# A change to a kernel

A Trainium2 kernel in Tile for eight cores. Each change is traced through the code before it is run; then its result is given, and at the end why.

## The inputs

From the reference program:

~~~python
kernel_name = 'mk_seq_postln_d1_jaxref_r4_962933'
~~~

The reference program's inputs, by name, type and shape, before any split over the cores:

~~~text
L0_attn_x: bfloat16 [1, 4096, 256]
L0_attn_Wqkv: bfloat16 [256, 768]
L0_attn_bqkv: bfloat16 [768]
L0_attn_gamma_q: bfloat16 [256]
L0_attn_beta_q: bfloat16 [256]
L0_attn_gamma_k: bfloat16 [256]
L0_attn_beta_k: bfloat16 [256]
L0_attn_Wo: bfloat16 [256, 256]
L0_attn_bo: bfloat16 [256]
L0_ffn_sg_w: bfloat16 [512, 256]
L0_ffn_su_w: bfloat16 [512, 256]
L0_ffn_sd_w: bfloat16 [256, 512]
L0_ffn_router_w: bfloat16 [8, 256]
L0_ffn_routing_bias: bfloat16 [8]
L0_ffn_wg: bfloat16 [8, 512, 256]
L0_ffn_wu: bfloat16 [8, 512, 256]
L0_ffn_wd: bfloat16 [8, 256, 512]
~~~

## The kernel

This version passes the check below.

~~~python
import ml_dtypes
import numpy as np
import concourse.bass as bass
import concourse.tile as tile
from concourse import libnrt, mybir
from concourse.dve_ops import TENSOR_MUL_SAT
BF = mybir.dt.bfloat16
F32 = mybir.dt.float32
ACTF = mybir.ActivationFunctionType
OP = mybir.AluOpType
RANKS = ("core_a", "core_b", "hbm")
P = 128
NT = 4
H = 16
D = 16
G = D + 1
WSH = 384
WEX = 3072
def input_shard_spec():
    return {
        "L0_attn_x": (None, RANKS, None),
        "L0_ffn_sg_w": (RANKS, None),
        "L0_ffn_su_w": (RANKS, None),
        "L0_ffn_sd_w": (RANKS, None),
        "L0_ffn_wg": (RANKS, None, None),
        "L0_ffn_wu": (RANKS, None, None),
        "L0_ffn_wd": (RANKS, None, None),
    }
def _const_table():
    p = np.arange(P)[:, None]
    m = np.arange(P)[None, :]
    cols = {}
    cols["ident"] = (p == m)
    cols["causal"] = (p <= m)
    cols["strict"] = (p < m)
    cols["ones"] = np.ones((P, P))
    cols["fold"] = (p % 16 == m % 16)
    cols["row0"] = (p == 0) & (m >= 0)
    cols["block"] = np.repeat((p // 16 == np.arange(8)[None, :])[:, :, None], G, 2).reshape(P, 8 * G)
    offs, parts, at = {}, [], 0
    for k, v in cols.items():
        offs[k] = (at, v.shape[1])
        at += v.shape[1]
        parts.append(np.asarray(v, np.float32))
    return np.concatenate(parts, 1).astype(ml_dtypes.bfloat16), offs
def _rank_table():
    r = np.arange(8)[:, None, None]
    p = np.arange(P)[None, :, None]
    m = np.arange(P)[None, None, :]
    return ((p % 16 == m % 16) & (p // 16 < r)).astype(ml_dtypes.bfloat16).reshape(8 * P, P)
def kernel(tc: tile.TileContext, ins: dict, outs: list) -> None:
    nc = tc.nc
    out = outs[0]
    x = ins["L0_attn_x"]
    pid = nc.partition_id()
    tab, offs = _const_table()
    ctab = nc.inline_tensor(tab, name="ctab")
    rtab = nc.inline_tensor(_rank_table(), name="rtab")
    par = np.stack([(np.arange(P) // 16) % 2 == 0, (np.arange(P) // 16) % 2 == 1], 1).astype(np.float32)
    ptab = nc.inline_tensor(par, name="ptab")
    p = np.arange(P)[:, None]
    FH = mybir.dt.float16
    i8 = nc.inline_tensor(
        np.concatenate(
            [
                np.arange(8)[None, :] + 0 * p,
                512 * np.arange(8)[None, :] + 0 * p,
                p // 16 == np.arange(8)[None, :],
                np.arange(NT)[None, :] * P + p,
            ],
            1,
        ).astype(np.float32),
        name="i8",
    )
    io = nc.inline_tensor(
        np.concatenate(
            [
                np.arange(256)[None, :] + 0 * p,
                p % 16 == np.arange(P)[None, :] % 16,
                np.arange(16)[None, :] + 0 * p,
                p == np.arange(P)[None, :] % 16,
            ],
            1,
        ).astype(np.float16),
        name="io",
    )
    V, S, T, GP = nc.vector, nc.scalar, nc.tensor, nc.gpsimd
    def values(eng, ap, lo_, hi_):
        _, v = nc.values_load_multi_w_load_instructions(
            ap,
            engines=[eng.engine],
            min_val=lo_,
            max_val=hi_,
            skip_runtime_bounds_check_because="a sum of 512 one-hot rows, floored where it is an extent",
        )
        return v
    ones = {}
    for eng, k in ((T, "pe"), (S, "act"), (V, "dve")):
        o1, o2 = eng.alloc_register(name=k + "_one"), eng.alloc_register(name=k + "_two")
        eng.reg_mov(o1, 1)
        eng.reg_mov(o2, 2)
        ones[k] = (o1, o2)
    import contextlib
    with contextlib.ExitStack() as st:
        cst = st.enter_context(tc.sbuf_pool(name="cst", bufs=1))
        xep = st.enter_context(tc.sbuf_pool(name="xep", bufs=8))
        wk = st.enter_context(tc.sbuf_pool(name="wk", bufs=2))
        psum = st.enter_context(tc.psum_pool(name="psum", bufs=1))
        def bank(i, shape, dt, name):
            return psum.tile(shape, dt, name=name, tag="bank%d" % i, offset=2048 * i)
        def ct(shape, dt, name):
            return cst.tile(shape, dt, name=name)
        xs = ct([P, NT, 256], BF, "xs")
        wqkv = ct([P, 2, 768], BF, "wqkv")
        C = ct([P, tab.shape[1]], BF, "C")
        bq = ct([P, 768], BF, "bq")
        bo = ct([P, 256], BF, "bo")
        warm = ct([P, 512], BF, "warm")
        V.memset(warm[:], 0.0)
        V.memset(bq[:], 0.0)
        V.memset(bo[:], 0.0)
        eps = ct([P, 1], F32, "eps")
        V.memset(eps[:], 1e-5)
        vaug = ct([P, NT, H, G], BF, "vaug")
        V.memset(vaug[:, :, :, D:G], 1.0)
        dummy = ct([P, 1], F32, "dummy")
        S.activation(dummy[:], eps[:], ACTF.Sqrt)
        yT = ct([P, 1536, 2], BF, "yT")
        GP.memset(yT[:], 0.0)
        yS = [ct([P, 512, 2], BF, "yS%d" % i) for i in range(2)]
        for t in yS:
            GP.memset(t[:], 0.0)
        pdum = ct([P, 8], BF, "pdum")
        GP.affine_select(pdum[:], yT[:, 0:4, :], [[1, 8]], OP.is_ge, 0.0, base=0, channel_multiplier=-1)
        xv = x[0].rearrange("(b p) c -> p b c", p=P)
        wv = ins["L0_attn_Wqkv"][:, :].rearrange("(h p) n -> p h n", p=P)
        nc.sync.dma_start(out=xs[:], in_=xv)
        nc.scalar.dma_start(out=C[:, 0:P], in_=ctab[:, 0:P])
        nc.sync.dma_start(out=wqkv[:, :, 256:768], in_=wv[:, :, 256:768])
        nc.scalar.dma_start(out=bq[0:1, :], in_=ins["L0_attn_bqkv"][:].unsqueeze(0))
        nc.scalar.dma_start(out=C[:, P:], in_=ctab[:, P:])
        nc.sync.dma_start(out=wqkv[:, :, 0:256], in_=wv[:, :, 0:256])
        wgn = ct([P, 4, 256], BF, "wgn")
        wun = ct([P, 4, 256], BF, "wun")
        wdn = ct([P, 2, 512], BF, "wdn")
        sgu = ct([P, 256], BF, "sgu")
        sdn = ct([32, 512], BF, "sdn")
        gc = ct([P, 2, 2, 2], BF, "gc")
        nc.sync.dma_start(out=sgu[0:64, :], in_=ins["L0_ffn_sg_w"][:, :])
        nc.sync.dma_start(out=sgu[64:128, :], in_=ins["L0_ffn_su_w"][:, :])
        nc.sync.dma_start(out=sdn[:], in_=ins["L0_ffn_sd_w"][:, :])
        for j, m in ((1, "k"), (0, "q")):
            for i, n in enumerate(["gamma", "beta"]):
                nc.scalar.dma_start(
                    out=gc[:, j, i, :],
                    in_=ins["L0_attn_" + n + "_" + m][:].rearrange("(h p) -> p h", p=P),
                    allow_slow_non_contiguous=True,
                )
        nc.sync.dma_start(out=wgn[:], in_=ins["L0_ffn_wg"][0].rearrange("(b p) c -> p b c", p=P))
        nc.sync.dma_start(out=wun[:], in_=ins["L0_ffn_wu"][0].rearrange("(b p) c -> p b c", p=P))
        nc.sync.dma_start(out=wdn[:], in_=ins["L0_ffn_wd"][0].rearrange("(b p) c -> p b c", p=P))
        pq = ct([P, 2], F32, "parq")
        nc.sync.dma_start(out=pq[:], in_=ptab[:, :])
        wo = ct([P, 2, 256], BF, "wo")
        nc.sync.dma_start(out=wo[:], in_=ins["L0_attn_Wo"][:, :].rearrange("(h p) n -> p h n", p=P))
        nc.sync.dma_start(out=bo[0:1, :], in_=ins["L0_attn_bo"][:].unsqueeze(0))
        rwn = ct([8, 256], BF, "rwn")
        nc.sync.dma_start(out=rwn[:], in_=ins["L0_ffn_router_w"][:, :])
        rbb = ct([P, 8], BF, "rbb")
        nc.sync.dma_start(out=rbb[:], in_=ins["L0_ffn_routing_bias"][:].partition_broadcast(P))
        rm = ct([P, P], BF, "rm")
        nc.sync.dma_start(out=rm[:], in_=rtab[bass.ds(pid * P, P), :])
        i8s = ct([P, 28], F32, "i8s")
        nc.sync.dma_start(out=i8s[:], in_=i8[:, :])
        iota8, e512, blk8, tok = i8s[:, 0:8], i8s[:, 8:16], i8s[:, 16:24], i8s[:, 24:28]
        ios = ct([P, 528], FH, "ios")
        nc.sync.dma_start(out=ios[:], in_=io[:, :])
        ioc, ifold, io16, irep = ios[:, 0:256], ios[:, 256:384], ios[:, 384:400], ios[0:16, 400:528]
        idf = ct([P, P], F32, "idf")
        def cc_(k):
            a, n = offs[k]
            return C[:, a : a + n]
        ident = cc_("ident")
        s16 = ct([16, 2 * 8 * G], BF, "s16")
        sall = ct([P, 2 * 8 * G], BF, "sall")
        wmine = ct([P, WEX], BF, "wmine")
        wall = ct([P, 8, WEX], BF, "wall")
        wshm = ct([P, WSH], BF, "wshm")
        wsh = ct([P, 8, WSH], BF, "wsh")
        ymine = ct([P, NT, 256], BF, "ymine")
        yall = ct([P, 8, NT, 256], BF, "yall")
        cc = st.enter_context(
            tc.collective(
                replica_groups=[list(range(8))],
                shared_outs=[sall[:], wsh[:], wall[:], yall[:]],
                sems=9,
            )
        )
        sem_s, sem_h = cc.sems[0:2]
        sem_w, sem_y = cc.sems[2:5], cc.sems[5:9]
        st.enter_context(
            tc.manual_schedule(
                engines={
                    mybir.EngineType.PE,
                    mybir.EngineType.Activation,
                    mybir.EngineType.DVE,
                    mybir.EngineType.Pool,
                }
            )
        )
        def heat(i, n):
            wp = bank(i, [P, 512], F32, name="warmp")
            for _ in range(n):
                T.matmul(wp[:], warm[:, 0:P], warm[:], start=True, stop=True, skip_group_check=True)
        heat(0, 7)
        xT = ct([P, 2, 512], BF, "xT")
        for hf in range(2):
            tp = bank(6 + hf, [P, 512], BF, name="tp")
            for tb in range(NT):
                T.transpose(tp[:, tb * P : (tb + 1) * P], xs[:, tb, hf * P : (hf + 1) * P], ident)
            V.tensor_copy(xT[:, hf, :], tp[:])
        V.tensor_copy(idf[:], ident)
        bs = ct([P, 2, NT, 6], F32, "bs")
        mv = ct([P, 2, NT, 2], F32, "mv")
        rs = ct([P, 2, NT], F32, "rs")
        nm = ct([P, 2, NT], F32, "nm")
        xn = ct([P, 2, NT, 256], BF, "xn")
        kn = ct([P, NT, 256], BF, "kn")
        kT = ct([P, 2, 512], BF, "kT")
        qF = ct([P, 2, 512], BF, "qF")
        qT = ct([P, 2, 2, 512], BF, "qT")
        gcf = ct([P, 2, 2, 2], F32, "gcf")
        kvs, src = [], {}
        def rstd(i):
            S.activation(rs[:, i], mv[:, i, :, 1], ACTF.Sqrt, scale=256.0 / 255.0)
            V.tensor_scalar(rs[:, i], rs[:, i], 1e-6, None, OP.add)
            V.reciprocal(rs[:, i], rs[:, i])
            V.scalar_tensor_tensor(nm[:, i], mv[:, i, :, 0], -1.0, rs[:, i], OP.mult, OP.mult)
        def stats(i, tb):
            V.bn_stats(bs[:, i, tb, :], src[i, tb])
            V.bn_aggr(mv[:, i, tb, :], bs[:, i, tb, :])
        def normed(i, tb, on_act):
            if on_act:
                S.activation(
                    xn[:, i, tb, :], src[i, tb], ACTF.Identity, bias=nm[:, i, tb : tb + 1], scale=rs[:, i, tb : tb + 1]
                )
            else:
                V.tensor_scalar(
                    xn[:, i, tb, :], src[i, tb], mv[:, i, tb, 0:1], rs[:, i, tb : tb + 1], OP.subtract, OP.mult
                )
        def flip(i, b):
            tp = bank(b, [P, 2, 512], BF, name="tpn")
            for tb in range(NT):
                for hf in range(2):
                    T.transpose(tp[:, hf, tb * P : (tb + 1) * P], xn[:, i, tb, hf * P : (hf + 1) * P], ident)
            return tp
        def square(i, hf, tp):
            S.activation(
                (qF, kT)[i][:, hf, :],
                tp[:, hf, :],
                ACTF.Square,
                bias=gcf[:, i, 1, hf : hf + 1],
                scale=gcf[:, i, 0, hf : hf + 1],
            )
        def parity(hf):
            for pr in range(2):
                V.tensor_scalar(qT[:, pr, hf, :], qF[:, hf, :], pq[:, pr : pr + 1], None, OP.mult)
        pieces = []
        for w_, base in ((wgn, 0), (wun, 1024)):
            for hf in range(2):
                pieces.append((base + hf * 512, [(w_[:, b, hf * P : (hf + 1) * P]) for b in range(4)]))
        for bb in range(2):
            pieces.append((2048 + bb * 512, [wdn[:, j, (2 * bb + i) * P : (2 * bb + i + 1) * P] for i in range(2) for j in range(2)]))
        wtps = {}
        inc_w = []
        def wflip(n, b):
            wtps[n] = bank(b, [P, 512], BF, name="wtp")
            for i, s in enumerate(pieces[n][1]):
                T.transpose(wtps[n][:, i * P : (i + 1) * P], s, ident)
        def wout(n):
            base = pieces[n][0]
            S.copy(wmine[:, base : base + 512], wtps[n][:])
        def wsend(n):
            a, b = n * 1024, (n + 1) * 1024
            inc_w.append(
                cc.remote_dma_broadcast_einops(
                    wall[:, :, a:b], wmine[:, a:b], remote_sem=sem_w[n], repeat="R p f -> S p R f"
                )
            )
        for tb in range(NT):
            ts = slice(tb * P, (tb + 1) * P)
            kv = bank(tb, [P, 512], F32, name="kv")
            kvs.append(kv)
            src[1, tb] = kv[:, 0:256]
            T.matmul(kv[:], cc_("row0"), bq[:, 256:768], start=True, stop=False)
            T.matmul(kv[:], xT[:, 0, ts], wqkv[:, 0, 256:768], start=False, stop=False)
            T.matmul(kv[:], xT[:, 1, ts], wqkv[:, 1, 256:768], start=False, stop=True)
            stats(1, tb)
            S.copy(vaug[:, tb, :, 0:D], kv[:, 256:512].rearrange("p (h g) -> p h g", h=H))
        rstd(1)
        for h2 in range(2):
            qp = bank(4 + h2, [P, 2, 256], F32, name="qp")
            for j in range(2):
                ts = slice((2 * h2 + j) * P, (2 * h2 + j + 1) * P)
                src[0, 2 * h2 + j] = qp[:, j, :]
                T.matmul(qp[:, j, :], cc_("row0"), bq[:, 0:256], start=j == 0, stop=False, skip_group_check=True)
                T.matmul(qp[:, j, :], xT[:, 0, ts], wqkv[:, 0, 0:256], start=False, stop=False, skip_group_check=True)
                T.matmul(qp[:, j, :], xT[:, 1, ts], wqkv[:, 1, 0:256], start=False, stop=True, skip_group_check=True)
        wsp = bank(7, [P, 384], BF, name="wsp")
        for i in range(2):
            T.transpose(wsp[:, i * P : (i + 1) * P], sgu[:, i * P : (i + 1) * P], ident)
        for b in range(4):
            T.transpose(wsp[:, 256 + b * 32 : 256 + (b + 1) * 32], sdn[:, b * P : (b + 1) * P], ident[0:32, 0:32])
        GP.tensor_copy(gcf[:], gc[:])
        for tb in range(NT):
            normed(1, tb, tb % 2 == 1)
        S.copy(wshm[:], wsp[:])
        inc_h = cc.remote_dma_broadcast_einops(wsh[:], wshm[:], remote_sem=sem_h, repeat="R p f -> S p R f")
        tk = flip(1, 6)
        wflip(0, 7)
        for tb in range(NT):
            stats(0, tb)
        rstd(0)
        for hf in range(2):
            square(1, hf, tk)
        for tb in range(NT):
            normed(0, tb, tb % 2 == 1)
        kb = bank(0, [P, NT, 2, P], BF, name="kb")
        for hf in range(2):
            for tb in range(NT):
                T.transpose(kb[:, tb, hf, :], kT[:, hf, tb * P : (tb + 1) * P], ident)
        tq = flip(0, 1)
        V.tensor_copy(kn[:], kb[:].rearrange("p b h c -> p b (h c)"))
        square(0, 0, tq)
        square(0, 1, tq)
        wout(0)
        kvm = ct([P, 2, 8 * G], BF, "kvm")
        blk2 = cc_("block").unsqueeze(1).to_broadcast([P, 2, 8 * G])
        def local_state(dst, t2, first, last):
            for hf in range(2):
                T.matmul(
                    dst[:, hf, :],
                    kn[:, t2, hf * P : (hf + 1) * P],
                    vaug[:, t2, hf * 8 : hf * 8 + 8, :],
                    start=first and hf == 0,
                    stop=last,
                    skip_group_check=True,
                )
        kt = bank(2, [P, 2, 8 * G], F32, name="kt")
        for tb in range(NT):
            local_state(kt, tb, tb == 0, tb == NT - 1)
        parity(0)
        V.tensor_tensor(kvm[:], kt[:], blk2, OP.mult)
        sp = bank(3, [P, 2 * 8 * G], F32, name="sp")
        T.matmul(sp[:], cc_("fold"), kvm[:], start=True, stop=True)
        parity(1)
        V.tensor_copy(s16[:], sp[0:16, :])
        inc_s = cc.remote_dma_broadcast_einops(sall[:], s16[:], remote_sem=sem_s, repeat="R f c -> S (R f) c")
        cc.wait_inc(sem_s, inc_s, acquire=[sall[:]])
        cc.wait_inc(sem_h, inc_h, acquire=[wsh[:]])
        causal4 = cc_("causal").unsqueeze(1).to_broadcast([P, 4, P])
        pTs = [ct([P, H, P], BF, "pT%d" % i) for i in range(NT)]
        kvl = ct([P, NT, 2, 8 * G], BF, "kvl")
        x1 = ct([P, NT, 256], F32, "x1")
        hi = ct([P, 512, 2], BF, "hi")
        lo = ct([P, 512, 2], BF, "lo")
        at = ct([P, NT, H, D], BF, "at")
        z = ct([P, NT, H], F32, "z")
        aT = ct([P, NT, 2, P], BF, "aT")
        lbs = ct([P, NT, 6], F32, "lbs")
        lmv = ct([P, NT, 2], F32, "lmv")
        lrs = ct([P, NT], F32, "lrs")
        lnm = ct([P, NT], F32, "lnm")
        rwT = ct([P, 2, 8], BF, "rwT")
        ACT_TILES = ((0, 2), (0, 2, 3), (0, 2), (0, 2, 3))
        def scores(tb, js):
            ts = slice(tb * P, (tb + 1) * P)
            for j in js:
                sc = bank(j, [P, 4, P], F32, name="sc")
                rows = slice(32 * j, 32 * j + 32)
                for n in range(4):
                    hf, pr = n // 2, n % 2
                    T.matmul(sc[:, n, :], kT[rows, hf, ts], qT[rows, pr, hf, ts], start=True, stop=True)
                dst = pTs[tb][:, 4 * j : 4 * j + 4, :]
                if j in ACT_TILES[tb]:
                    S.copy(dst, sc[:])
                    GP.affine_select(dst, dst, [[0, 4], [1, P]], OP.is_ge, 0.0, base=0, channel_multiplier=-1)
                else:
                    V.tensor_tensor(dst, sc[:], causal4, OP.mult)
        pres = {}
        def earlier(tb):
            pres[tb] = bank(4 + tb, [P, 2, 8 * G], F32, name="pre")
            for t2 in range(tb):
                local_state(pres[tb], t2, t2 == 0, False)
        def prefix(tb):
            T.matmul(pres[tb][:], rm[:], sall[:], start=tb == 0, stop=True, skip_group_check=True)
            V.tensor_tensor(kvl[:, tb], pres[tb][:], blk2, OP.mult)
        tail = {}
        def st1(tb):
            ts = slice(tb * P, (tb + 1) * P)
            o = bank(4 + tb, [P, H, G], F32, name="o")
            for n in range(H):
                j, hf, pr = n // 4, (n % 4) // 2, n % 2
                h = hf * 8 + 2 * j + pr
                T.matmul(o[:, h, :], pTs[tb][:, n, :], vaug[:, tb, h, :], start=n == 0, stop=False, skip_group_check=True)
            for hf in range(2):
                T.matmul(
                    o[:, hf * 8 : hf * 8 + 8, :], qF[:, hf, ts], kvl[:, tb, hf, :],
                    start=False, stop=hf == 1, skip_group_check=True,
                )
            V.tensor_scalar(z[:, tb], o[:, :, D], 1e-6, None, OP.add)
            V.reciprocal(z[:, tb], z[:, tb])
            V.tensor_tensor(at[:, tb], o[:, :, 0:D], z[:, tb].unsqueeze(2).to_broadcast([P, H, D]), OP.mult)
        def st2(tb):
            tp = bank(4 + tb, [P, 256], BF, name="atp")
            for hf in range(2):
                T.transpose(tp[:, hf * P : (hf + 1) * P], at[:, tb, hf * 8 : hf * 8 + 8, :], ident)
            S.copy(aT[:, tb], tp[:].rearrange("p (h t) -> p h t", h=2))
        def st3(tb):
            r = bank(4 + tb, [P, 256], F32, name="prj")
            tail[tb] = r
            T.matmul(r[:], cc_("row0"), bo[:], start=True, stop=False)
            T.matmul(r[:], ident, xs[:, tb, :], start=False, stop=False)
            T.matmul(r[:], aT[:, tb, 0, :], wo[:, 0, :], start=False, stop=False)
            T.matmul(r[:], aT[:, tb, 1, :], wo[:, 1, :], start=False, stop=True)
            V.bn_stats(lbs[:, tb, :], r[:])
            V.bn_aggr(lmv[:, tb, :], lbs[:, tb, :])
            S.activation(lrs[:, tb : tb + 1], lmv[:, tb, 1:2], ACTF.Sqrt, bias=eps[:])
            V.reciprocal(lrs[:, tb : tb + 1], lrs[:, tb : tb + 1])
        def st4(tb):
            r = tail[tb]
            if tb < NT - 1:
                V.scalar_tensor_tensor(
                    lnm[:, tb : tb + 1], lmv[:, tb, 0:1], -1.0, lrs[:, tb : tb + 1], OP.mult, OP.mult
                )
                S.activation(
                    x1[:, tb, :], r[:], ACTF.Identity, bias=lnm[:, tb : tb + 1], scale=lrs[:, tb : tb + 1]
                )
            else:
                S.activation(dummy[:], lrs[:, tb : tb + 1], ACTF.Sigmoid)
                V.tensor_scalar(
                    x1[:, tb, :], r[:], lmv[:, tb, 0:1], lrs[:, tb : tb + 1], OP.subtract, OP.mult
                )
        def st5(tb):
            ts = slice(tb * P, (tb + 1) * P)
            tp = bank(4 + tb, [P, 2, P], F32, name="xtp")
            for hf in range(2):
                T.transpose(tp[:, hf, :], x1[:, tb, hf * P : (hf + 1) * P], idf[:])
            hv = hi[:, ts, :].rearrange("p t h -> p h t")
            S.copy(hv, tp[:])
            V.tensor_tensor(lo[:, ts, :].rearrange("p t h -> p h t"), tp[:], hv, OP.subtract)
        def st6(tb):
            ts = slice(tb * P, (tb + 1) * P)
            for n, (s_, hf) in enumerate([(hi, 0), (hi, 1), (lo, 0), (lo, 1)]):
                T.matmul(lg[:, tb, :], s_[:, ts, hf], rwT[:, hf, :], start=n == 0, stop=n == 3)
        wflip(1, 7)
        wout(1)
        wsend(0)
        for tb in range(NT):
            earlier(tb)
        scores(0, (0, 1, 2, 3))
        scores(1, (0, 1))
        prefix(0)
        scores(1, (2, 3))
        prefix(1)
        st1(0)
        scores(2, (0, 1))
        st2(0)
        scores(2, (2, 3))
        prefix(2)
        st3(0)
        st1(1)
        scores(3, (0, 1))
        st4(0)
        st2(1)
        scores(3, (2, 3))
        prefix(3)
        st3(1)
        st1(2)
        st5(0)
        st4(1)
        st2(2)
        rtp = bank(3, [P, 16], BF, name="rtp")
        for hf in range(2):
            T.transpose(rtp[:, hf * 8 : hf * 8 + 8], rwn[:, hf * P : (hf + 1) * P], ident[0:8, 0:8])
        S.copy(rwT[:], rtp[:].rearrange("p (h e) -> p h e", h=2))
        st3(2)
        st1(3)
        st5(1)
        st4(2)
        st2(3)
        wflip(2, 1)
        wout(2)
        st3(3)
        lg = bank(0, [P, NT, 8], F32, name="lg")
        st6(0)
        st5(2)
        wflip(3, 2)
        wout(3)
        wsend(1)
        st4(3)
        st6(1)
        wflip(4, 1)
        wout(4)
        st6(2)
        st5(3)
        wflip(5, 2)
        st6(3)
        wout(5)
        wsend(2)
        wsg = ct([P, 2, 2, 8, 64], BF, "wsg")
        for hf in range(2):
            for which in range(2):
                a = hf * P + which * 64
                V.tensor_copy(wsg[:, which, hf], wsh[:, :, a : a + 64])
        hTs = pTs[0].rearrange("p (b n) t -> p b (n t)", b=4)
        sgate, sup, ssl = {}, {}, {}
        def shared_up(b):
            for which, dst in ((0, sgate), (1, sup)):
                ps = bank(((2, 3), (4, 5), (6, 7), (2, 4))[b][which], [P, 512], F32, name="sgu_ps")
                dst[b] = ps
                for hf in range(2):
                    T.matmul(ps[:], wsg[:, which, hf, 2 * b : 2 * b + 2, :], hi[:, :, hf], start=hf == 0, stop=hf == 1)
        def shared_silu(b):
            ssl[b] = wk.tile([P, 512], BF, name="sl", bufs=4)
            S.activation(ssl[b][:], sgate[b][:], ACTF.Silu)
        def shared_mul(b):
            V.tensor_tensor(hTs[:, b, :], sup[b][:], ssl[b][:], OP.mult)
        U32 = mybir.dt.uint32
        hi32 = hi[:].rearrange("p t h -> p (t h)").bitcast(U32)
        yT32 = yT[:, 0:1024, :].rearrange("p t h -> p (t h)").bitcast(U32)
        def dispatch(e):
            xe = xep.tile([P, 516, 2], BF, name="xe")
            GP.indirect_copy(
                xe[:].rearrange("p t h -> p (t h)").bitcast(U32), hi32, idx[:, e * 32 : e * 32 + 33], True
            )
            return xe
        pb = ct([P, NT, 8], F32, "pb")
        V.tensor_tensor(pb[:], lg[:], rbb[:].unsqueeze(1).to_broadcast([P, NT, 8]), OP.add)
        S.activation(pb[:], pb[:], ACTF.Sigmoid)
        S.activation(dummy[:], pb[:, 0, 0:1], ACTF.Silu)
        mx = ct([P, NT, 8], F32, "mx")
        mi = ct([P, NT, 8], mybir.dt.uint32, "mi")
        for tb in range(NT):
            V.max(mx[:, tb, :], pb[:, tb, :])
        for tb in range(NT):
            V.max_index(mi[:, tb, :], mx[:, tb, :], pb[:, tb, :])
        mif = ct([P, 2, NT], F32, "mif")
        V.tensor_copy(mif[:], mi[:, :, 0:2].rearrange("p b c -> p c b"))
        oh = ct([P, 2, NT, 8], BF, "oh")
        V.tensor_tensor(
            oh[:],
            iota8.unsqueeze(1).unsqueeze(1).to_broadcast([P, 2, NT, 8]),
            mif[:].unsqueeze(3).to_broadcast([P, 2, NT, 8]),
            OP.is_equal,
        )
        ohs = ct([P, NT, 8], BF, "ohs")
        V.tensor_tensor(ohs[:], oh[:, 0], oh[:, 1], OP.add)
        sm = ct([P, NT], F32, "sm")
        V.tensor_tensor(sm[:], mx[:, :, 0], mx[:, :, 1], OP.add)
        V.reciprocal(sm[:], sm[:])
        w2 = ct([P, 2, NT], BF, "w2")
        V.tensor_tensor(
            w2[:], mx[:, :, 0:2].rearrange("p b c -> p c b"), sm[:].unsqueeze(1).to_broadcast([P, 2, NT]), OP.mult
        )
        shared_up(0)
        shared_silu(0)
        shared_up(1)
        shared_silu(1)
        rk = bank(1, [P, NT + 1, 8], F32, name="rk")
        T.matmul(rk[:, 0:NT, :], cc_("strict"), ohs[:], start=True, stop=False, skip_group_check=True)
        for tb in range(NT):
            T.matmul(
                rk[:, tb + 1 :, :],
                cc_("ones"),
                ohs[:, tb, :].unsqueeze(1).to_broadcast([P, NT - tb, 8]),
                start=False,
                stop=tb == NT - 1,
                skip_group_check=True,
            )
        R2 = ct([P, NT, 8], F32, "R2")
        V.tensor_tensor(R2[:], rk[:, 0:NT, :], e512.unsqueeze(1).to_broadcast([P, NT, 8]), OP.add)
        cnt = ct([1, 8], mybir.dt.uint16, "cnt")
        V.tensor_scalar(cnt[:], rk[0:1, NT, :], 1.0, None, OP.max)
        pt = ct([P, 2, NT, 8], F32, "pt")
        V.tensor_tensor(pt[:], oh[:], R2[:].unsqueeze(1).to_broadcast([P, 2, NT, 8]), OP.mult)
        pos = ct([P, 8], F32, "pos")
        V.tensor_reduce(pos[:], pt[:], axis=mybir.AxisListType.X, op=OP.add)
        fi = ct([P, 8], mybir.dt.int32, "fi")
        V.tensor_scalar(fi[:], pos[:], 1.0 / 16.0, -0.46875, OP.mult, OP.add)
        fl = ct([P, 8], F32, "fl")
        V.tensor_copy(fl[:], fi[:])
        md = ct([P, 8], F32, "md")
        V.scalar_tensor_tensor(md[:], fl[:], -16.0, pos[:], OP.mult, OP.add)
        B = ct([P, 8, 256], FH, "B")
        V.tensor_scalar(B[:, 0, :], ioc, fl[:, 0:1], None, OP.is_equal)
        A0 = ct([P, 8, 16], FH, "A0")
        V.tensor_tensor(
            A0[:], io16.unsqueeze(1).to_broadcast([P, 8, 16]), md[:].unsqueeze(2).to_broadcast([P, 8, 16]), OP.is_equal
        )
        V.tensor_scalar(B[:, 1, :], ioc, fl[:, 1:2], None, OP.is_equal)
        A = ct([P, 2, NT, 16], FH, "A")
        V.tensor_tensor(
            A[:],
            A0[:].rearrange("p (c b) m -> p c b m", c=2),
            tok.unsqueeze(1).unsqueeze(3).to_broadcast([P, 2, NT, 16]),
            OP.mult,
        )
        for i in range(2, 8):
            V.tensor_scalar(B[:, i, :], ioc, fl[:, i : i + 1], None, OP.is_equal)
        shared_up(2)
        shared_silu(2)
        ip = bank(0, [16, 256], F32, name="ip")
        for i in range(8):
            T.matmul(ip[:], A[:, i // NT, i % NT, :], B[:, i, :], start=i == 0, stop=i == 7)
        i16 = ct([16, 256], FH, "i16")
        V.tensor_copy(i16[:], ip[:])
        iq = bank(1, [P, 256], F32, name="iq")
        T.matmul(iq[:], irep, i16[:], start=True, stop=True)
        idx = ct([P, 257], mybir.dt.uint16, "idx")
        GP.memset(idx[:], 0)
        V.tensor_copy(idx[:, 0:256], iq[:])
        xes = [dispatch(e) for e in range(8)]
        shared_up(3)
        shared_silu(3)
        wB = ct([P, 2, 512, 2], BF, "wB")
        wrows = []
        for c in range(2):
            wp = bank((6, 0)[c], [P, 512], F32, name="wp")
            for tb in range(NT):
                T.matmul(
                    wp[:, tb * P : (tb + 1) * P], w2[:, c, tb : tb + 1].to_broadcast([P, P]), ident, start=True, stop=True
                )
            wrow = wk.tile([P, 512], BF, name="wrow")
            S.copy(wrow[:], wp[:])
            wrows.append(wrow)
        for i in range(3):
            cc.wait_inc(sem_w[i], inc_w[i], acquire=[wall[:, :, i * 1024 : (i + 1) * 1024]])
        regs = {}
        def extents(eng, k):
            ns = values(eng, cnt[0:1, 0:8], 1, 512)
            o1, o2 = ones[k]
            for e in range(0, 8, 2):
                r = [eng.shape_register(2 * e + i) for i in range(4)]
                full = lambda a, n: [(a, n), (o1, o1), (o1, o1), (o1, o1)]
                eng.move_shape(r, [full(o1, ns[e]), full(o2, ns[e]), full(o1, ns[e + 1]), full(o2, ns[e + 1])])
                regs[k, e], regs[k, e + 1] = r[0:2], r[2:4]
        shared_mul(0)
        shared_mul(1)
        for eng, k in ((S, "act"), (V, "dve"), (T, "pe")):
            extents(eng, k)
        shared_mul(2)
        shared_mul(3)
        ogt = ct([P, 2, NT, 8], BF, "ogt")
        V.tensor_tensor(
            ogt[:],
            iota8.unsqueeze(1).unsqueeze(1).to_broadcast([P, 2, NT, 8]),
            mif[:].unsqueeze(3).to_broadcast([P, 2, NT, 8]),
            OP.is_gt,
        )
        op_ = bank(1, [P, 8], F32, name="op_")
        for i in range(8):
            T.matmul(op_[:], cc_("ones"), ogt[:, i // NT, i % NT, :], start=i == 0, stop=i == 7)
        off = ct([P, 8], F32, "off")
        V.tensor_copy(off[:], op_[:])
        offi = ct([1, 8], mybir.dt.uint16, "offi")
        V.tensor_copy(offi[:], op_[0:1, :])
        o512 = ct([P, 8], F32, "o512")
        V.tensor_tensor(o512[:], off[:], e512, OP.subtract)
        R3 = ct([P, NT, 8], F32, "R3")
        V.tensor_tensor(R3[:], R2[:], o512[:].unsqueeze(1).to_broadcast([P, NT, 8]), OP.add)
        pt3 = ct([P, 2, NT, 8], F32, "pt3")
        V.tensor_tensor(pt3[:], oh[:], R3[:].unsqueeze(1).to_broadcast([P, 2, NT, 8]), OP.mult)
        pc = ct([P, 8], F32, "pc")
        V.tensor_reduce(pc[:], pt3[:], axis=mybir.AxisListType.X, op=OP.add)
        dd = ct([P, 8, 8], FH, "dd")
        V.tensor_tensor(
            dd[:], blk8.unsqueeze(1).to_broadcast([P, 8, 8]), pc[:].unsqueeze(2).to_broadcast([P, 8, 8]), OP.mult
        )
        offr = values(GP, offi[0:1, :], 0, 1024)
        for c in range(2):
            GP.tensor_copy(wB[:, c], wrows[c][:].unsqueeze(2).to_broadcast([P, 512, 2]))
        cidx = ct([P, 65], mybir.dt.uint16, "cidx")
        def combine_index():
            cp = bank(1, [P, 64], F32, name="cp")
            T.matmul(cp[:], ifold, dd[:], start=True, stop=True)
            V.memset(cidx[:], 0)
            V.tensor_copy(cidx[:, 0:64], cp[:])
        def up(e, xe):
            p1, p2 = regs["pe", e]
            a1, a2 = regs["act", e]
            v1, v2 = regs["dve", e]
            hT = wk.tile([P, 4, 512], BF, name="hT")
            for b in range(4):
                gu = []
                for which in range(2):
                    ps = bank(2 * (b % 3) + which, [P, 512], F32, name="gu")
                    gu.append(ps)
                    for hf in range(2):
                        a = which * 1024 + hf * 512 + b * P
                        T.matmul(
                            ps[:].shape_from_register(p1),
                            wall[:, e, a : a + P],
                            xe[:, 0:512, hf].shape_from_register(p2),
                            start=hf == 0,
                            stop=hf == 1,
                        )
                sl = wk.tile([P, 512], BF, name="sl", bufs=4)
                S.activation(sl[:].shape_from_register(a1), gu[0][:].shape_from_register(a1), ACTF.Silu)
                V.custom_op(
                    TENSOR_MUL_SAT,
                    out=hT[:, b, :].shape_from_register(v1),
                    in0=gu[1][:].shape_from_register(v1),
                    in1=sl[:].shape_from_register(v1),
                    s0=3.3895e38,
                    s1=-3.3895e38,
                )
            return hT
        def down(e, hT):
            p1, p2 = regs["pe", e]
            for hf in range(2):
                y = bank(6 + hf, [P, 512], F32, name="y")
                for b in range(4):
                    a = 2048 + b * 256 + hf * P
                    T.matmul(
                        y[:].shape_from_register(p1),
                        wall[:, e, a : a + P],
                        hT[:, b, :].shape_from_register(p1),
                        start=b == 0,
                        stop=b == 3,
                    )
                dst = yS[e % 2][:, :, hf]
                a1, a2 = regs["act", e]
                v1, v2 = regs["dve", e]
                if hf == 0:
                    S.activation(dst.shape_from_register(a2), y[:].shape_from_register(a1), ACTF.Copy)
                else:
                    V.tensor_copy(dst.shape_from_register(v2), y[:].shape_from_register(v1))
            GP.tensor_copy(
                yT[:].rearrange("p t h -> p (t h)").bitcast(U32)[:, bass.ds(offr[e], 512)],
                yS[e % 2][:].rearrange("p t h -> p (t h)").bitcast(U32),
            )
        prev = None
        for e in range(8):
            h = up(e, xes[e])
            if prev is not None:
                down(e - 1, prev)
            prev = h
        combine_index()
        down(7, prev)
        racc = [bank(_, [P, 2, 256], F32, name="racc") for _ in range(2)]
        for tb in range(NT):
            ts = slice(tb * P, (tb + 1) * P)
            for b in range(4):
                rhs = wsh[:, :, 256 + b * 32 : 288 + b * 32]
                T.matmul(
                    racc[tb // 2][:, tb % 2, :], hTs[:, b, ts], rhs,
                    start=b == 0 and tb % 2 == 0, stop=False, skip_group_check=True,
                )
        for tb in range(NT):
            ts = slice(tb * P, (tb + 1) * P)
            for src in (hi, lo):
                for hf in range(2):
                    T.matmul(
                        racc[tb // 2][:, tb % 2, hf * P : (hf + 1) * P], src[:, ts, hf], ident,
                        start=False, stop=False, skip_group_check=True,
                    )
        S.activation(dummy[:], yS[1][:, 0, 0:1], ACTF.Sqrt, scale=0.0)
        for c in range(2):
            yg = xep.tile([P, 516, 2], BF, name="xe")
            GP.indirect_copy(
                yg[:].rearrange("p t h -> p (t h)").bitcast(U32), yT32, cidx[:, c * 32 : c * 32 + 33], True
            )
            V.tensor_tensor(yg[:, 0:512], yg[:, 0:512], wB[:, c], OP.mult)
            for tb in range(NT):
                ts = slice(tb * P, (tb + 1) * P)
                for hf in range(2):
                    T.matmul(
                        racc[tb // 2][:, tb % 2, hf * P : (hf + 1) * P], yg[:, ts, hf], ident,
                        start=False, stop=c == 1 and hf == 1, skip_group_check=True,
                    )
        for tb in range(NT):
            r = racc[tb // 2][:, tb % 2, :]
            V.bn_stats(lbs[:, tb, :], r)
            V.bn_aggr(lmv[:, tb, :], lbs[:, tb, :])
        S.activation(lrs[:], lmv[:, :, 1], ACTF.Sqrt, bias=eps[:])
        V.reciprocal(lrs[:], lrs[:])
        V.scalar_tensor_tensor(lnm[:], lmv[:, :, 0], -1.0, lrs[:], OP.mult, OP.mult)
        for tb in range(NT):
            r = racc[tb // 2][:, tb % 2, :]
            if tb % 2 == 0:
                S.activation(
                    ymine[:, tb, :], r, ACTF.Identity, bias=lnm[:, tb : tb + 1], scale=lrs[:, tb : tb + 1]
                )
            else:
                V.tensor_scalar(ymine[:, tb, :], r, lmv[:, tb, 0:1], lrs[:, tb : tb + 1], OP.subtract, OP.mult)
        for arm in tc.SwitchCoreId([mybir.EngineType.Pool, mybir.EngineType.SP], n=128):
            me = arm.logical % 8
            dst = libnrt.logical_to_physical_core_id(arm.logical - me, arm.node_id_4) % 128
            to = libnrt.PhysicalAddress.from_phys(dst, node_id=arm.node_id_4)
            mask, left = 0, libnrt.get_dma_mask_from_physical(int(arm) % 128, dst)
            for _ in range(8):
                mask |= left & -left
                left &= left - 1
            for tb in range(NT):
                cc.remote_dma(
                    yall[:, me, tb, :],
                    ymine[:, tb, :],
                    remote_sem=sem_y[tb],
                    pid=to.pnc,
                    routing_id=to.rid,
                    dma_engine_mask=mask,
                )
            if me == 0:
                for tb in range(NT):
                    cc.wait_inc(sem_y[tb], 64, acquire=[yall[:, :, tb, :]])
                    nc.sync.dma_start(
                        out=out[0].rearrange("(r b p) c -> p r b c", r=8, p=P)[:, :, tb, :], in_=yall[:, :, tb, :]
                    )
~~~

## The check

Each version is built for the chip and then run in the instruction-level simulator with its race detector on. The run must end, and the outputs must be finite and agree with the reference within bounds. A version can fail by a data race, a semaphore race, a deadlock, NaN or inf, wrong values, a read of memory that it has not written, or a refusal by the build. The simulator fills memory that was never written with NaN and refuses most reads of bytes that still belong to an earlier tile. Tile gives a tile its slot at its first write; tiles of one tag take their slots in the order in which the code first writes them, while other ready work may be reordered; a deadlock over slots is found when the kernel is built. The race detector takes semaphore waits and drains, with what follows from them, as order. Queue order serves between TensorE's matmuls and transposes, except in the row-tile case below; on another engine it does not order a compute instruction's write after an earlier compute instruction's read, whatever the distance. It also counts as data races, when nothing orders them, two engines on one PSUM bank and 32-partition quadrant, reads included; two matmuls from different row tiles of one tiling mode into one bank and quadrant; and two Pool instructions in which different Q7 cores both read or both write the same 16 partitions, the cores being counted from each operand's start partition. A wait on an engine's compute instruction covers its earlier compute instructions. Most reads of SBUF or PSUM bytes last written under another tensor's name are refused, padding included.

## Change 1, to the kernel above

~~~diff
--- before.py
+++ after.py
@@ -136,10 +136,9 @@
         wv = ins["L0_attn_Wqkv"][:, :].rearrange("(h p) n -> p h n", p=P)
         nc.sync.dma_start(out=xs[:], in_=xv)
         nc.scalar.dma_start(out=C[:, 0:P], in_=ctab[:, 0:P])
-        nc.sync.dma_start(out=wqkv[:, :, 256:768], in_=wv[:, :, 256:768])
+        nc.sync.dma_start(out=wqkv[:], in_=wv)
         nc.scalar.dma_start(out=bq[0:1, :], in_=ins["L0_attn_bqkv"][:].unsqueeze(0))
         nc.scalar.dma_start(out=C[:, P:], in_=ctab[:, P:])
-        nc.sync.dma_start(out=wqkv[:, :, 0:256], in_=wv[:, :, 0:256])
         wgn = ct([P, 4, 256], BF, "wgn")
         wun = ct([P, 4, 256], BF, "wun")
         wdn = ct([P, 2, 512], BF, "wdn")
@@ -220,10 +219,10 @@
                 T.transpose(tp[:, tb * P : (tb + 1) * P], xs[:, tb, hf * P : (hf + 1) * P], ident)
             V.tensor_copy(xT[:, hf, :], tp[:])
         V.tensor_copy(idf[:], ident)
-        bs = ct([P, 2, NT, 6], F32, "bs")
-        mv = ct([P, 2, NT, 2], F32, "mv")
-        rs = ct([P, 2, NT], F32, "rs")
-        nm = ct([P, 2, NT], F32, "nm")
+        bs = ct([P, NT, 2, 6], F32, "bs")
+        mv = ct([P, NT, 2, 2], F32, "mv")
+        rs = ct([P, NT, 2], F32, "rs")
+        nm = ct([P, NT, 2], F32, "nm")
         xn = ct([P, 2, NT, 256], BF, "xn")
         kn = ct([P, NT, 256], BF, "kn")
         kT = ct([P, 2, 512], BF, "kT")
@@ -231,22 +230,28 @@
         qT = ct([P, 2, 2, 512], BF, "qT")
         gcf = ct([P, 2, 2, 2], F32, "gcf")
         kvs, src = [], {}
-        def rstd(i):
-            S.activation(rs[:, i], mv[:, i, :, 1], ACTF.Sqrt, scale=256.0 / 255.0)
-            V.tensor_scalar(rs[:, i], rs[:, i], 1e-6, None, OP.add)
-            V.reciprocal(rs[:, i], rs[:, i])
-            V.scalar_tensor_tensor(nm[:, i], mv[:, i, :, 0], -1.0, rs[:, i], OP.mult, OP.mult)
-        def stats(i, tb):
-            V.bn_stats(bs[:, i, tb, :], src[i, tb])
-            V.bn_aggr(mv[:, i, tb, :], bs[:, i, tb, :])
+        def root(p):
+            t2 = slice(2 * p, 2 * p + 2)
+            S.activation(rs[:, t2], mv[:, t2, :, 1], ACTF.Sqrt, scale=256.0 / 255.0)
+        def rstd(p):
+            t2 = slice(2 * p, 2 * p + 2)
+            V.tensor_scalar(rs[:, t2], rs[:, t2], 1e-6, None, OP.add)
+            V.reciprocal(rs[:, t2], rs[:, t2])
+            if p == 0:
+                V.scalar_tensor_tensor(nm[:, t2], mv[:, t2, :, 0], -1.0, rs[:, t2], OP.mult, OP.mult)
+        def stats(tb):
+            for i in (1, 0):
+                V.bn_stats(bs[:, tb, i, :], src[i, tb])
+            for i in (1, 0):
+                V.bn_aggr(mv[:, tb, i, :], bs[:, tb, i, :])
         def normed(i, tb, on_act):
             if on_act:
                 S.activation(
-                    xn[:, i, tb, :], src[i, tb], ACTF.Identity, bias=nm[:, i, tb : tb + 1], scale=rs[:, i, tb : tb + 1]
+                    xn[:, i, tb, :], src[i, tb], ACTF.Identity, bias=nm[:, tb, i : i + 1], scale=rs[:, tb, i : i + 1]
                 )
             else:
                 V.tensor_scalar(
-                    xn[:, i, tb, :], src[i, tb], mv[:, i, tb, 0:1], rs[:, i, tb : tb + 1], OP.subtract, OP.mult
+                    xn[:, i, tb, :], src[i, tb], mv[:, tb, i, 0:1], rs[:, tb, i : i + 1], OP.subtract, OP.mult
                 )
         def flip(i, b):
             tp = bank(b, [P, 2, 512], BF, name="tpn")
@@ -277,9 +282,9 @@
             wtps[n] = bank(b, [P, 512], BF, name="wtp")
             for i, s in enumerate(pieces[n][1]):
                 T.transpose(wtps[n][:, i * P : (i + 1) * P], s, ident)
-        def wout(n):
+        def wout(n, on_act=True):
             base = pieces[n][0]
-            S.copy(wmine[:, base : base + 512], wtps[n][:])
+            (S.copy if on_act else V.tensor_copy)(wmine[:, base : base + 512], wtps[n][:])
         def wsend(n):
             a, b = n * 1024, (n + 1) * 1024
             inc_w.append(
@@ -287,53 +292,72 @@
                     wall[:, :, a:b], wmine[:, a:b], remote_sem=sem_w[n], repeat="R p f -> S p R f"
                 )
             )
-        for tb in range(NT):
+        qps = []
+        def qkv(tb):
             ts = slice(tb * P, (tb + 1) * P)
+            j = tb % 2
             kv = bank(tb, [P, 512], F32, name="kv")
             kvs.append(kv)
+            if j == 0:
+                qps.append(bank(4 + tb // 2, [P, 2, 256], F32, name="qp"))
+            qp = qps[tb // 2]
             src[1, tb] = kv[:, 0:256]
+            src[0, tb] = qp[:, j, :]
             T.matmul(kv[:], cc_("row0"), bq[:, 256:768], start=True, stop=False)
             T.matmul(kv[:], xT[:, 0, ts], wqkv[:, 0, 256:768], start=False, stop=False)
             T.matmul(kv[:], xT[:, 1, ts], wqkv[:, 1, 256:768], start=False, stop=True)
-            stats(1, tb)
-            S.copy(vaug[:, tb, :, 0:D], kv[:, 256:512].rearrange("p (h g) -> p h g", h=H))
+            T.matmul(qp[:, j, :], cc_("row0"), bq[:, 0:256], start=j == 0, stop=False, skip_group_check=True)
+            T.matmul(qp[:, j, :], xT[:, 0, ts], wqkv[:, 0, 0:256], start=False, stop=False, skip_group_check=True)
+            T.matmul(qp[:, j, :], xT[:, 1, ts], wqkv[:, 1, 0:256], start=False, stop=True, skip_group_check=True)
+        def values_out(tb):
+            S.copy(vaug[:, tb, :, 0:D], kvs[tb][:, 256:512].rearrange("p (h g) -> p h g", h=H))
+        qkv(0)
+        stats(0)
+        values_out(0)
+        qkv(1)
+        stats(1)
+        values_out(1)
+        root(0)
+        qkv(2)
+        rstd(0)
+        stats(2)
+        for i in (1, 0):
+            for tb in range(2):
+                normed(i, tb, True)
+        qkv(3)
+        stats(3)
+        root(1)
         rstd(1)
-        for h2 in range(2):
-            qp = bank(4 + h2, [P, 2, 256], F32, name="qp")
-            for j in range(2):
-                ts = slice((2 * h2 + j) * P, (2 * h2 + j + 1) * P)
-                src[0, 2 * h2 + j] = qp[:, j, :]
-                T.matmul(qp[:, j, :], cc_("row0"), bq[:, 0:256], start=j == 0, stop=False, skip_group_check=True)
-                T.matmul(qp[:, j, :], xT[:, 0, ts], wqkv[:, 0, 0:256], start=False, stop=False, skip_group_check=True)
-                T.matmul(qp[:, j, :], xT[:, 1, ts], wqkv[:, 1, 0:256], start=False, stop=True, skip_group_check=True)
+        values_out(2)
+        values_out(3)
+        for i in (1, 0):
+            for tb in range(2, 4):
+                normed(i, tb, False)
+        GP.tensor_copy(gcf[:], gc[:])
         wsp = bank(7, [P, 384], BF, name="wsp")
         for i in range(2):
             T.transpose(wsp[:, i * P : (i + 1) * P], sgu[:, i * P : (i + 1) * P], ident)
         for b in range(4):
             T.transpose(wsp[:, 256 + b * 32 : 256 + (b + 1) * 32], sdn[:, b * P : (b + 1) * P], ident[0:32, 0:32])
-        GP.tensor_copy(gcf[:], gc[:])
-        for tb in range(NT):
-            normed(1, tb, tb % 2 == 1)
         S.copy(wshm[:], wsp[:])
         inc_h = cc.remote_dma_broadcast_einops(wsh[:], wshm[:], remote_sem=sem_h, repeat="R p f -> S p R f")
+        heat(2, 2)
         tk = flip(1, 6)
         wflip(0, 7)
-        for tb in range(NT):
-            stats(0, tb)
-        rstd(0)
+        wout(0, False)
         for hf in range(2):
             square(1, hf, tk)
-        for tb in range(NT):
-            normed(0, tb, tb % 2 == 1)
+        heat(2, 2)
+        tq = flip(0, 1)
         kb = bank(0, [P, NT, 2, P], BF, name="kb")
         for hf in range(2):
             for tb in range(NT):
                 T.transpose(kb[:, tb, hf, :], kT[:, hf, tb * P : (tb + 1) * P], ident)
-        tq = flip(0, 1)
-        V.tensor_copy(kn[:], kb[:].rearrange("p b h c -> p b (h c)"))
+        wflip(1, 3)
         square(0, 0, tq)
         square(0, 1, tq)
-        wout(0)
+        wout(1, False)
+        V.tensor_copy(kn[:], kb[:].rearrange("p b h c -> p b (h c)"))
         kvm = ct([P, 2, 8 * G], BF, "kvm")
         blk2 = cc_("block").unsqueeze(1).to_broadcast([P, 2, 8 * G])
         def local_state(dst, t2, first, last):
@@ -356,6 +380,7 @@
         parity(1)
         V.tensor_copy(s16[:], sp[0:16, :])
         inc_s = cc.remote_dma_broadcast_einops(sall[:], s16[:], remote_sem=sem_s, repeat="R f c -> S (R f) c")
+        wsend(0)
         cc.wait_inc(sem_s, inc_s, acquire=[sall[:]])
         cc.wait_inc(sem_h, inc_h, acquire=[wsh[:]])
         causal4 = cc_("causal").unsqueeze(1).to_broadcast([P, 4, P])
@@ -373,16 +398,17 @@
         lnm = ct([P, NT], F32, "lnm")
         rwT = ct([P, 2, 8], BF, "rwT")
         ACT_TILES = ((0, 2), (0, 2, 3), (0, 2), (0, 2, 3))
-        def scores(tb, js):
+        def scores(tb, gs):
             ts = slice(tb * P, (tb + 1) * P)
-            for j in js:
-                sc = bank(j, [P, 4, P], F32, name="sc")
-                rows = slice(32 * j, 32 * j + 32)
+            for g in gs:
+                sc = bank(g, [P, 4, P], F32, name="sc")
+                hf = g // 2
                 for n in range(4):
-                    hf, pr = n // 2, n % 2
+                    j, pr = 2 * (g % 2) + n // 2, n % 2
+                    rows = slice(32 * j, 32 * j + 32)
                     T.matmul(sc[:, n, :], kT[rows, hf, ts], qT[rows, pr, hf, ts], start=True, stop=True)
-                dst = pTs[tb][:, 4 * j : 4 * j + 4, :]
-                if j in ACT_TILES[tb]:
+                dst = pTs[tb][:, 4 * g : 4 * g + 4, :]
+                if g in ACT_TILES[tb]:
                     S.copy(dst, sc[:])
                     GP.affine_select(dst, dst, [[0, 4], [1, P]], OP.is_ge, 0.0, base=0, channel_multiplier=-1)
                 else:
@@ -394,20 +420,22 @@
                 local_state(pres[tb], t2, t2 == 0, False)
         def prefix(tb):
             T.matmul(pres[tb][:], rm[:], sall[:], start=tb == 0, stop=True, skip_group_check=True)
+        def masked(tb):
             V.tensor_tensor(kvl[:, tb], pres[tb][:], blk2, OP.mult)
         tail = {}
         def st1(tb):
             ts = slice(tb * P, (tb + 1) * P)
             o = bank(4 + tb, [P, H, G], F32, name="o")
-            for n in range(H):
-                j, hf, pr = n // 4, (n % 4) // 2, n % 2
-                h = hf * 8 + 2 * j + pr
-                T.matmul(o[:, h, :], pTs[tb][:, n, :], vaug[:, tb, h, :], start=n == 0, stop=False, skip_group_check=True)
+            tail[tb] = o
+            for h in range(H):
+                T.matmul(o[:, h, :], pTs[tb][:, h, :], vaug[:, tb, h, :], start=h == 0, stop=False, skip_group_check=True)
             for hf in range(2):
                 T.matmul(
                     o[:, hf * 8 : hf * 8 + 8, :], qF[:, hf, ts], kvl[:, tb, hf, :],
                     start=False, stop=hf == 1, skip_group_check=True,
                 )
+        def stz(tb):
+            o = tail[tb]
             V.tensor_scalar(z[:, tb], o[:, :, D], 1e-6, None, OP.add)
             V.reciprocal(z[:, tb], z[:, tb])
             V.tensor_tensor(at[:, tb], o[:, :, 0:D], z[:, tb].unsqueeze(2).to_broadcast([P, H, D]), OP.mult)
@@ -426,9 +454,9 @@
             V.bn_stats(lbs[:, tb, :], r[:])
             V.bn_aggr(lmv[:, tb, :], lbs[:, tb, :])
             S.activation(lrs[:, tb : tb + 1], lmv[:, tb, 1:2], ACTF.Sqrt, bias=eps[:])
-            V.reciprocal(lrs[:, tb : tb + 1], lrs[:, tb : tb + 1])
         def st4(tb):
             r = tail[tb]
+            V.reciprocal(lrs[:, tb : tb + 1], lrs[:, tb : tb + 1])
             if tb < NT - 1:
                 V.scalar_tensor_tensor(
                     lnm[:, tb : tb + 1], lmv[:, tb, 0:1], -1.0, lrs[:, tb : tb + 1], OP.mult, OP.mult
@@ -448,64 +476,72 @@
                 T.transpose(tp[:, hf, :], x1[:, tb, hf * P : (hf + 1) * P], idf[:])
             hv = hi[:, ts, :].rearrange("p t h -> p h t")
             S.copy(hv, tp[:])
-            V.tensor_tensor(lo[:, ts, :].rearrange("p t h -> p h t"), tp[:], hv, OP.subtract)
+            tail[tb] = tp
+        def stl(tb):
+            ts = slice(tb * P, (tb + 1) * P)
+            hv = hi[:, ts, :].rearrange("p t h -> p h t")
+            V.tensor_tensor(lo[:, ts, :].rearrange("p t h -> p h t"), tail[tb][:], hv, OP.subtract)
         def st6(tb):
             ts = slice(tb * P, (tb + 1) * P)
             for n, (s_, hf) in enumerate([(hi, 0), (hi, 1), (lo, 0), (lo, 1)]):
                 T.matmul(lg[:, tb, :], s_[:, ts, hf], rwT[:, hf, :], start=n == 0, stop=n == 3)
-        wflip(1, 7)
-        wout(1)
-        wsend(0)
+        scores(0, (0, 1, 2, 3))
+        scores(1, (0, 1, 2, 3))
         for tb in range(NT):
             earlier(tb)
-        scores(0, (0, 1, 2, 3))
-        scores(1, (0, 1))
-        prefix(0)
-        scores(1, (2, 3))
-        prefix(1)
+        for tb in range(NT):
+            prefix(tb)
+        masked(0)
+        masked(1)
+        scores(2, (0, 1, 2, 3))
         st1(0)
-        scores(2, (0, 1))
+        masked(2)
+        stz(0)
+        scores(3, (0, 1, 2, 3))
+        masked(3)
+        st1(1)
+        stz(1)
         st2(0)
-        scores(2, (2, 3))
-        prefix(2)
+        st1(2)
         st3(0)
-        st1(1)
-        scores(3, (0, 1))
+        stz(2)
+        st2(1)
         st4(0)
-        st2(1)
-        scores(3, (2, 3))
-        prefix(3)
+        st1(3)
+        stz(3)
         st3(1)
-        st1(2)
         st5(0)
+        st2(2)
         st4(1)
-        st2(2)
+        stl(0)
+        st3(2)
+        st5(1)
+        st2(3)
+        st4(2)
+        stl(1)
         rtp = bank(3, [P, 16], BF, name="rtp")
         for hf in range(2):
             T.transpose(rtp[:, hf * 8 : hf * 8 + 8], rwn[:, hf * P : (hf + 1) * P], ident[0:8, 0:8])
+        st3(3)
         S.copy(rwT[:], rtp[:].rearrange("p (h e) -> p h e", h=2))
-        st3(2)
-        st1(3)
-        st5(1)
-        st4(2)
-        st2(3)
+        lg = bank(0, [P, NT, 8], F32, name="lg")
         wflip(2, 1)
+        wflip(3, 2)
+        st5(2)
+        st4(3)
         wout(2)
-        st3(3)
-        lg = bank(0, [P, NT, 8], F32, name="lg")
-        st6(0)
-        st5(2)
-        wflip(3, 2)
         wout(3)
         wsend(1)
-        st4(3)
+        stl(2)
+        st6(0)
         st6(1)
         wflip(4, 1)
+        wflip(5, 2)
+        st5(3)
+        stl(3)
+        st6(2)
+        st6(3)
         wout(4)
-        st6(2)
-        st5(3)
-        wflip(5, 2)
-        st6(3)
         wout(5)
         wsend(2)
         wsg = ct([P, 2, 2, 8, 64], BF, "wsg")
~~~

### Trace

1. The hunks, in order.
- `wqkv` is loaded by one sync DMA instead of two.
- `bs`, `mv`, `rs`, `nm` become token-block-major; `root`/`rstd` work on pairs of blocks, and `stats(tb)` does K and Q together.
- `wout` gains `on_act`.
- `qkv(tb)` writes banks 0-3 (`kv`) and 4-5 (`qp`) together. `heat(2, 2)` is added twice, and `wflip(1, 3)` and `wout(1, False)` move earlier.
- `wsend(0)` moves before the waits on `sem_s` and `sem_h`.
- `scores` groups its banks by `g` rather than by row group `j`.
- `prefix` is split into `prefix` and `masked`, `st1` into `st1` and `stz`, `st5` into `st5` and `stl`; the `lrs` reciprocal moves to `st4`.
- The calls are reordered; `lg`, `wflip` and `wout` shift.

2. The load. `wv` is `[P, 2, 768]` and `wqkv` is `[P, 2, 768]`. The same bytes are written once, before the first `qkv`. Closed by the matching shapes.

3. Statistics layout. For p=0, `t2` is 0:2. `mv[:, 0:2, :, 1]` is [P,2,2] and so is `rs[:, 0:2]`. Is `nm` read where it was not written? `rstd` writes it only `if p == 0`, for blocks 0 and 1. `normed(i, tb, True)` is called for tb 0 and 1 only, and blocks 2 and 3 use `False`, which reads `mv[:, tb, i, 0:1]`. Closed by the call arguments. `root(0)` follows `stats(1)`, and `rstd(0)` follows `root(0)`; each reads data already produced.

4. `qp` bank sharing. Block 0: `start=j == 0` is true on the first matmul in bank 4, and DVE then reads `qp[:, 0, :]`. Block 1 writes columns 256-511 of that bank with `start=False`. Are the bits right? The first start cleared the whole bank, so block 1's first matmul overwrites and its next two add. The DVE read in `stats(0)` against the PE write in `qkv(1)` is one bank of one tensor, two engines, which the framework serialises. Blocks 2 and 3 repeat this in bank 5. Closed.

5. Bank reuse before attention. `wsp` takes bank 7 after the `tp` of `xT` was copied. The first `heat(2, 2)` takes bank 2 after `values_out(2)` and `normed(1, 2, False)` read `kv` 2. `wflip(1, 3)` takes bank 3 after block 3's readers are in the code, and `sp` takes bank 3 after `wout(1, False)`. `kb` takes bank 0, `tq` bank 1, `kt` bank 2. Each reuse follows its earlier tile's readers on the manual queues, and a release orders it. No cycle: DVE meets `wout(0)`, `wout(1)`, `kn`, and each waits only on PE work that is earlier in PE order. `V.tensor_copy` from PSUM to bf16 SBUF is a legal read.

6. `wsend(0)`. Columns 0:1024 of `wmine` come from pieces 0 (base 0) and 1 (base 512), both written above by `wout(0, False)` and `wout(1, False)`. `inc_w[0]` is appended first, then `wsend(1)` and `wsend(2)`, so the index used by the later waits agrees. Closed.

7. `scores`, head order. g=0: `hf`=0, n=0..3 gives j=0,0,1,1 and heads 0..3. g=3: `hf`=1, j=2,2,3,3 and heads 12..15. Head h is hf*8+2j+pr; for g=3, n=2: 8+6+0=14, slot 4*3+2=14. `st1` now reads `pTs[tb][:, h, :]` with `vaug[:, tb, h, :]`. The values agree.

8. `scores`, row tiles. The old code had
`rows = slice(32 * j, 32 * j + 32)` with `sc = bank(j, ...)`: all four matmuls of bank j used row tile 32j. The new code has `sc = bank(g, ...)` and, inside the loop, `j, pr = 2 * (g % 2) + n // 2, n % 2`. First trip, tb=0, g=0, bank 0:
- n=0, 1: rows 0:32, row tile 0, columns 0-255.
- n=2, 3: rows 32:64, row tile 32, columns 256-511.
Middle trip, tb=1, g=1, bank 1: rows 64:96, then 96:128. Last trip, tb=3, g=3, bank 3: rows 64:96, then 96:128.
Each output is `sc[:, n, :]`, 128 partitions, so all four quadrants of one 2 KiB bank. Is anything between n=1 and n=2 that orders them? All are `T.matmul` of one loop, with no read by another engine between them and so no semaphore; the first reader is the `S.copy` or DVE multiply after n=3. The framework gives two TensorE instructions queue order only. The Trainium skill's PSUM page says that different row tiles cannot access one bank at the same time and that two such writes into one bank and quadrant raise a collision. It leaves synchronisation to software, and disjoint columns do not help, because the unit is the bank and quadrant. The tiling mode is the same for the two (32 rows, 128 columns). The check excludes queue order across row tiles. The suspicion stands, on every one of the 16 groups.

9. `masked`, `st1`, `stz`. `pre` of block tb sits in bank 4+tb; `masked(tb)` reads it before `st1(tb)` reuses the bank: masked(0) and masked(1) come before `st1(0)`, masked(2) before `st1(2)`, masked(3) before `st1(1)` and `st1(3)`. `earlier(0)` writes nothing, and `prefix(0)` starts with `start=True`. `tail[0]` is `o` until `stz(0)`, `r` after `st3(0)`, and `tp` after `st5(0)`, with `stl(0)` later. `st4(0)` precedes `st5(0)`, and `st4(3)` precedes `st5(3)`. Closed.

10. Tail. `lg` in bank 0 is first written in `st6(0)`, after `scores(3)` readers and after `stl(0)`. `st6(2)` and `st6(3)` follow `stl(2)` and `stl(3)`. `wflip(2, 1)` and `wflip(3, 2)` have both banks read by `wout(2)` and `wout(3)` before `wflip(4, 1)` and `wflip(5, 2)`, enforced by release. `rwT` is written before `st6(0)`. Closed.

11. Weighing. Layout, indices, semaphores and bank turnover all close. One fault remains, certain on every schedule and met at the first `scores(0, ...)` group: matmuls on row tiles 0 and 32 write bank 0 in the same quadrants with only queue order between them. The values would otherwise match, so the forecast is a PSUM data race, reported by the race detector.

Verdict before the run: it fails with a data race (chance of passing: 4 in 100).

### Result

The version failed with a data race.

~~~text
concourse.bass_interp.WorkerRaceCondition: Worker process crashed during simulation: 1 (exit code 1), 2 (exit code 1), 3 (exit code 1), 4 (exit code 1), 5 (exit code 1), 6 (exit code 1), 7 (exit code 1), 8 (exit code 1)
Worker 1 raised bass_rust.PsumBankConflict: PSUM bank conflict (core 0): PE WRITE(sc_387) and the earlier PE WRITE(sc_387) both use PSUM bank 0, partitions 0-31, and nothing orders them: the earlier instruction is PE instruction #184 and engine PE is only synchronized with PE instructions through #178. PSUM collision: two Tensor Engine matmuls from different row tiles (stationary operands at SBUF partitions 0 and 32, tiling mode 32x128) write the same PSUM bank quadrant (partitions 0-127 and 0-127) without ordering. The PE array runs different row tiles of one tiling mode concurrently; on trn2 [cut]
Prior Instruction I-389 :  PE Matmult out=[dt.float32@sc_387_set+128:[[512, 128], [1, 128]]] in=[dt.bfloat16@qT_222_set+1024:[[2048, 32], [1, 128]], dt.bfloat16@kT_220_set:[[1024, 32], [1, 128]]] start_tensor_calc=True stop_tensor_calc=True tile_size=(32, 128) tile_position=(0, 0) ldweights=False  layer=timed_kernel
Current Instruction I-390 :  PE Matmult out=[dt.float32@sc_387_set+256:[[512, 128], [1, 128]]] in=[dt.bfloat16@qT_222_set+65536:[[2048, 32], [1, 128]], dt.bfloat16@kT_220_set+32768:[[1024, 32], [1, 128]]] start_tensor_calc=True stop_tensor_calc=True tile_size=(32, 128) tile_position=(32, 0) ldweights=False  layer=timed_kernel
Prior Instruction Traceback:
File "kernel.py", line 488, in kernel
scores(0, (0, 1, 2, 3))
File "kernel.py", line 409, in scores
T.matmul(sc[:, n, :], kT[rows, hf, ts], qT[rows, pr, hf, ts], start=True, stop=True)
~~~

## Trying a fix

Step 8 already found this fault: `PE WRITE(sc_387)` #184, at `tile_position=(0, 0)`, and I-390, at `(32, 0)`, are its n=1 and n=2 in bank 0. A repair must give each bank one row tile; `st1` must then map each head to its slot.

~~~diff
--- before.py
+++ after.py
@@ -403,8 +403,7 @@
             for g in gs:
                 sc = bank(g, [P, 4, P], F32, name="sc")
-                hf = g // 2
+                rows = slice(32 * g, 32 * g + 32)
                 for n in range(4):
-                    j, pr = 2 * (g % 2) + n // 2, n % 2
-                    rows = slice(32 * j, 32 * j + 32)
+                    hf, pr = n // 2, n % 2
                     T.matmul(sc[:, n, :], kT[rows, hf, ts], qT[rows, pr, hf, ts], start=True, stop=True)
                 dst = pTs[tb][:, 4 * g : 4 * g + 4, :]
@@ -429,5 +428,6 @@
             tail[tb] = o
             for h in range(H):
-                T.matmul(o[:, h, :], pTs[tb][:, h, :], vaug[:, tb, h, :], start=h == 0, stop=False, skip_group_check=True)
+                n = 4 * ((h % 8) // 2) + 2 * (h // 8) + h % 2
+                T.matmul(o[:, h, :], pTs[tb][:, n, :], vaug[:, tb, h, :], start=h == 0, stop=False, skip_group_check=True)
             for hf in range(2):
                 T.matmul(
~~~

In `scores`, bank g now receives only row tile 32g, so no two row tiles of `scores` share a bank. Slot 4g+2hf+pr holds head 8hf+2g+pr; the new expression inverts that, for example head 14 to slot 14 and head 8 to slot 2. No tile or byte is added. The remaining risk is a second fault in the reordered tail or the earlier send, which the first race hid; steps 5, 6, 9 and 10 hold on recount. Chance of passing: 87 in 100.

The patched version passed the check.

The run confirms that one row tile per bank in `scores` and the new slot map pass together; neither hunk was run alone, and nothing was run on a chip. The patch cures the fault and gives up head-ordered `pTs` slots, while `st1` still walks heads in order. "A repair must give each bank one row tile" is too strong: a wait between the two row tiles would also order them.

## Why change 1 failed

The deciding rule, from the Trainium skill's PSUM page and the check's own text, is that two row tiles of one tiling mode may not write one bank and quadrant without an order between them. Before the change, bank j took its rows from j alone, which protected these lines. On a chip the same writes would do harm: the skill reports error 1004 at four or more fp32 columns per matmul, and these have 128.

The trace in hindsight. Step 8 decided it. Steps 5, 6, 9 and 10 hold: the patched version keeps their bank order and the early `wsend(0)`, and it passes.

The releases in steps 5 and 10 rest on the framework, where a tile's release depends on all of its accessors; the kernel's own lines do not print it.

To carry over. When matmuls on row tiles (here 32-row slices) are regrouped over PSUM banks, list for each bank the start partitions of the stationary operands: writes from two different row tiles of one tiling mode into one bank and quadrant need a wait or a drain between them, even on disjoint columns.
